# A change to a kernel

A Trainium2 kernel in raw Bass. Each change is traced through the code before it is run; then its result is given, and at the end why.

## The inputs

From the reference program:

~~~python
kernel_name = 'mk_sandwich_d1_jaxref_r8_9cdc19'
_drawn_inputs = setup_inputs
def setup_inputs(seed: int=0):
    np.random.seed(seed)
    _w = jnp.asarray
    def _L0_attn_setup():
        import jax, jax.numpy as jnp
        import numpy as np
        EPS = 1e-08
        def rms_norm(x, scale):
            d = x.shape[-1]
            norm = jnp.linalg.norm(x, ord=2, axis=-1, keepdims=True)
            rms = norm * d ** (-0.5)
            return scale * (x / (rms + EPS))
        key = jax.random.key(seed)
        ks = jax.random.split(key, 4)
        B, N, C, H = (2, 256, 128, 16)
        hd = C // H
        x = jax.random.normal(ks[0], (B, N, C), dtype=jnp.float32)
        Wqkv = jax.random.normal(ks[1], (C, 3 * C), dtype=jnp.float32) * C ** (-0.5)
        Wproj = jax.random.normal(ks[2], (C, C), dtype=jnp.float32) * C ** (-0.5)
        bproj = jnp.zeros((C,), dtype=jnp.float32)
        q_scale = jnp.ones((hd,), dtype=jnp.float32)
        k_scale = jnp.ones((hd,), dtype=jnp.float32)
        return {'x': x, 'Wqkv': Wqkv, 'Wproj': Wproj, 'bproj': bproj, 'q_scale': q_scale, 'k_scale': k_scale}
    _L0_attn_in = _L0_attn_setup()
    def _L0_ffn_setup():
        import jax, jax.numpy as jnp
        import numpy as np
        E, K = (8, 2)
        DM, DE = (128, 352)
        B, S = (1, 256)
        EPS = 1e-06
        def _rmsnorm(x, w):
            var = jnp.mean(jnp.square(x), axis=-1, keepdims=True)
            return x * jax.lax.rsqrt(var + EPS) * w
        key = jax.random.key(seed)
        kx, kg, k1, k2, k3 = jax.random.split(key, 5)
        def kaiming_uniform(k, shape, fan_in):
            bound = 1.0 / np.sqrt(fan_in)
            return jax.random.uniform(k, shape, jnp.float32, -bound, bound)
        return {'x': jax.random.normal(kx, (B, S, DM), jnp.float32), 'gate_w': kaiming_uniform(kg, (E, DM), DM), 'rms_w': jnp.ones((DM,), jnp.float32), 'W1': kaiming_uniform(k1, (E, DE, DM), DE * DM), 'W2': kaiming_uniform(k2, (E, DE, DM), DE * DM), 'W3': kaiming_uniform(k3, (E, DM, DE), DM * DE)}
    _L0_ffn_in = _L0_ffn_setup()
    _d = {'L0_attn_x': _L0_attn_in['x'], 'L0_attn_Wqkv': _L0_attn_in['Wqkv'], 'L0_attn_Wproj': _L0_attn_in['Wproj'], 'L0_attn_bproj': _L0_attn_in['bproj'], 'L0_attn_q_scale': _L0_attn_in['q_scale'], 'L0_attn_k_scale': _L0_attn_in['k_scale'], 'L0_ffn_gate_w': _L0_ffn_in['gate_w'], 'L0_ffn_rms_w': _L0_ffn_in['rms_w'], 'L0_ffn_W1': _L0_ffn_in['W1'], 'L0_ffn_W2': _L0_ffn_in['W2'], 'L0_ffn_W3': _L0_ffn_in['W3']}
    _x0 = _d['L0_attn_x']
    _d['L0_attn_x'] = jax.random.normal(jax.random.fold_in(jax.random.key(seed), 1), (4, 512, 128), dtype=_x0.dtype)
    del _x0
    return _d
def setup_inputs(seed=0):
    import zlib
    import numpy as np
    out = dict(_drawn_inputs(seed))
    spreads = {'L0_attn_bproj': (0.0, 0.1),
     'L0_attn_q_scale': (1.0, 0.2),
     'L0_attn_k_scale': (1.0, 0.2),
     'L0_ffn_rms_w': (1.0, 0.6)}
    factors = {'L0_ffn_gate_w': 47.621, 'L0_ffn_W1': 44.297, 'L0_ffn_W2': 43.579, 'L0_ffn_W3': 43.438}
    for name, (base, spread) in spreads.items():
        noise = np.random.default_rng([zlib.crc32(name.encode()), seed]).standard_normal(out[name].shape)
        drawn = base * np.exp(spread * noise) if base else spread * noise
        out[name] = jnp.asarray(drawn.astype(out[name].dtype))
    for name, factor in factors.items():
        out[name] = (out[name] * factor).astype(out[name].dtype)
    return out
~~~

## The kernel

This version passes the check below. Parts that the changes do not touch are left out, as marked.

~~~python
import concourse.bass as bass
from concourse import mybir
from contextlib import ExitStack
F32 = mybir.dt.float32
F16 = mybir.dt.float16
U32 = mybir.dt.uint32
ALU = mybir.AluOpType
ACT = mybir.ActivationFunctionType
AX = mybir.AxisListType
P = 128
B, N, C = 4, 512, 128
T = N // P
H, HD = 16, 8
G = H // 4
E, DE = 8, 352
PARTS = [(0, 128), (128, 128), (256, 96)]
TILES = E * len(PARTS)
# ... lines 18 to 33 stand in the diff
def spread(ap, axis, n):
    shape = list(ap.shape)
    shape[axis] = n
# ... lines 37 to 46 stand in the diff
        self.eng, self.sem, self.b, self.per, self.n = eng, sem, b, per, 0
    def do(self, instruction):
        self.n += 1
        assert self.n <= self.per
        instruction.then_inc(self.sem, 1)
    def wait(self):
        self.eng.wait_ge(self.sem, self.b * self.per + self.n)
def layers(nc, x, wqkv, wproj, bproj, q_scale, k_scale, gate_wT, rms_w, w1T, w2T, w3T, out):
    with ExitStack() as ctx:
        def sb(name, shape, dt=F32):
            return ctx.enter_context(nc.sbuf_tensor(name, shape, dt))
        def sem(name):
            return ctx.enter_context(nc.semaphore(name))
        stream = sb("stream", [P, B * T, C])
# ... lines 61 to 63 left out
        rms_sb = sb("rms_sb", [P, C])
# ... lines 65 to 72 left out
        gw_hi = sb("gw_hi", [P, E], F16)
        gw_lo = sb("gw_lo", [P, E], F16)
# ... lines 75 to 81 stand in the diff
        shift0 = sb("shift0", [P, 1])
        shift = sb("shift", [P, 1])
        held_dve = sb("held_dve", [P, 1])
        warm = sb("warm", [P, 1])
        held_pool = sb("held_pool", [P, 1])
        stats = sb("stats", [P, T, 6])
        moments = sb("moments", [P, T, 2])
        var_eps = sb("var_eps", [P, T])
        rstd = sb("rstd", [P, T])
        xn = sb("xn", [P, T, C])
        xnT = sb("xnT", [P, N])
        qkv = sb("qkv", [P, T, 3 * C])
# ... lines 94 to 99 stand in the diff
        qn = sb("qn", [P, T * H, HD])
        kn = sb("kn", [P, T, H * HD])
# ... lines 102 to 104 left out
        v_ext = sb("v_ext", [P, T * H, 32])
# ... lines 106 to 114 left out
        p_moments = sb("p_moments", [P, T, 2])
        p_var = sb("p_var", [P, T])
# ... lines 117 to 126 stand in the diff
        top = sb("top", [P, T, E])
        top_at = sb("top_at", [P, T, E], U32)
        top_no = sb("top_no", [P, T, 2])
        gap = sb("gap", [P, T])
        e2 = sb("e2", [P, T])
        e_sum = sb("e_sum", [P, T])
        e_inv = sb("e_inv", [P, T])
# ... lines 134 to 141 stand in the diff
        hid = sb("hid", [P, HR, N])
        acc = sb("acc", [P, T, C])
        f_stats = sb("f_stats", [P, T, 6])
        f_moments = sb("f_moments", [P, T, 2])
        f_var = sb("f_var", [P, T])
        f_rstd = sb("f_rstd", [P, T])
        fn = sb("fn", [P, T, C])
        result = sb("result", [P, T, C])
        bank = [ctx.enter_context(nc.psum_tensor(f"bank{i}", [P, N], F32)) for i in range(8)]
        o_bank, misc = bank[2], bank[7]
# ... lines 152 to 156 left out
        def down_banks(att):
            return bank[6:7] if att is not None else [bank[6], bank[1]]
        s_wqkv = sem("wqkv_in")
        s_x0, s_x, s_small, s_attn_w, s_ffn_w, s_w3 = (
            sem(n) for n in ("x0_in", "x_in", "small_in", "attn_w_in", "ffn_w_in", "w3_in"))
        s_id0, s_ident, s_ident16, s_const, s_vzero = (
            sem(n) for n in ("ident_zero", "ident", "ident16", "constants", "v_zero"))
        s_c = sem("constant_steps")
        s_split = sem("weights_split")
        s_full, s_free = sem("misc_full"), sem("misc_free")
        s_prep = sem("prep_steps")
        s_var, s_rstd = sem("prep_var"), sem("prep_rstd")
        s_xn, s_msq, s_rms = sem("xn_ready"), sem("msq_ready"), sem("rms_ready")
        s_qkn, s_high = sem("qk_normed"), sem("high_parts")
        s_stack, s_v = sem("stack_ready"), sem("v_ready")
        s_qk, s_exp, s_pv, s_o, s_attn = (
            sem(n) for n in ("scores_done", "probs_done", "pv_done", "o_copied", "attn_steps"))
        s_post, s_pvar, s_prstd, s_y = (
            sem(n) for n in ("post_steps", "post_var", "post_rstd", "y_ready"))
        s_ms = sem("mean_square_steps")
# ... lines 177 to 190 stand in the diff
            return ap[:, bass.ds(b * T + t, 1), :].rearrange("p a c -> p (a c)")
        def batch_of(ap, b):
            if isinstance(b, int):
                return ap[:, b, :]
# ... lines 195 to 207 stand in the diff
            sp.dma_start(stream[:, 0:T, :], rows[:, 0:T, :]).then_inc(s_x0, 16)
            sp.dma_start(wqkv_sb[:, :], wqkv).then_inc(s_wqkv, 16)
            sp.dma_start(qs_sb[:, :], q_scale).then_inc(s_small, 16)
# ... lines 211 to 216 left out
            sp.dma_start(w_raw[:, 0, :], w1T).then_inc(s_ffn_w, 16)
            sp.dma_start(w_raw[:, 1, :], w2T).then_inc(s_ffn_w, 16)
            for i, (first, rows_i) in enumerate(PARTS):
# ... lines 220 to 238 stand in the diff
                               base=0, pattern=[[-1, P]], channel_multiplier=1).then_inc(s_ident, 1)
            pool.iota(expert_no[:, :], [[1, E]], base=0, channel_multiplier=0,
                      allow_small_or_imprecise_dtypes=True).then_inc(s_const, 1)
            pool.memset(v_ext[:, :, :], 0.0).then_inc(s_vzero, 1)
# ... lines 243 to 280 stand in the diff
            pe.wait_ge(s_wqkv, 16)
            pe.wait_ge(s_ident16, 1)
            def fill(uses, name):
# ... lines 284 to 286 left out
                if not isinstance(n, int) or n > 0:
                    pe.wait_ge(s_free, n)
            def transposes(dst, src, what):
# ... lines 290 to 296 stand in the diff
                    pe.wait_ge(s_xn, prep + 1)
                    fill(uses, name)
                    ins = transposes(misc, lambda t: xn[:, t, :], ident)
# ... lines 300 to 329 left out
                elif name == "yT":
                    pe.wait_ge(s_y, att + 1)
                    fill(uses, name)
                    for s in range(2):
                        for t in range(T):
                            at = s * N + t * P
# ... lines 336 to 350 stand in the diff
                    n = 4 * u + j
                    if n >= len(banks):
                        pe.wait_ge(s_exp, b * 4 * UNITS + n - len(banks) + 1)
# ... lines 354 to 358 left out
            def weighted(b, u):
# ... lines 360 to 369 left out
                ins.then_inc(s_pv, 1)
            def expand(b, k, which, y_b, banks):
                e, i = divmod(k, len(PARTS))
                at, rows = e * DE + PARTS[i][0], PARTS[i][1]
                dst, done, used = banks[k % len(banks)], (s_up, s_gate)[which], (s_act, s_hid)[which]
                pe.wait_ge(used, upto(b * TILES + k + 1 - len(banks)))
                hi, lo = (w[:, which, at:at + rows] for w in (w_hi, w_lo))
                pe.matmul(dst[0:rows, :], hi, y_b[:, 0:N], start=True, stop=False)
                pe.matmul(dst[0:rows, :], hi, y_b[:, N:2 * N], start=False, stop=False)
                pe.matmul(dst[0:rows, :], lo, y_b[:, 0:N], start=False, stop=True).then_inc(done, 1)
            def contract(b, k, banks):
                e, i = divmod(k, len(PARTS))
                rows = PARTS[i][1]
                pe.wait_ge(s_hid, upto(b * TILES + k + 1))
                if i == 0:
                    pe.wait_ge(s_comb, upto(b * E + e + 1 - len(banks)))
                for t in range(T):
                    ins = pe.matmul(banks[e % len(banks)][:, t * C:(t + 1) * C], hid[0:rows, k % HR, t * P:(t + 1) * P],
# ... lines 388 to 412 stand in the diff
                        expand(ffn, s, 0, y_ffn, up_banks)
                        expand(ffn, s, 1, y_ffn, g_banks)
                    if att is not None and s < UNITS:
                        scores(att, s, 1, s_banks)
                    if att is not None and 1 <= s <= UNITS:
# ... lines 418 to 438 stand in the diff
                act.wait_ge(s_full, uses[name] + 1)
                act.activation(dst, src, ACT.Copy).then_inc(s_free, 1)
            def misc_use(name, uses, att, prep):
                misc = misc_bank(name, att)
# ... lines 443 to 458 left out
            def high_parts(b):
                act.wait_ge(s_qkn, b + 1)
                for dst, src in ((stack[:, 0, :, 0, :, :], qn), (stack[:, 1, :, :, 0, :], kw)):
                    ins = act.activation(dst, spread(src[:, :, :].rearrange("p n (a c) -> p n a c", a=1), 2, 2),
                                         ACT.Copy)
                ins.then_inc(s_high, 1)
# ... lines 465 to 479 left out
            def tanh(b, k):
                rows = PARTS[k % len(PARTS)][1]
# ... lines 482 to 519 stand in the diff
            c.do(v.scalar_tensor_tensor(out=qks[:, :], in0=qs_sb[:, :], scalar=HD ** -0.5, in1=ks_sb[:, :],
                                        op0=ALU.mult, op1=ALU.mult))
# ... lines 522 to 528 left out
            c.do(v.tensor_scalar(shift0[:, :], qks_max[:, :], -float(HD), SAFE, ALU.mult, ALU.add))
            c.wait()
# ... lines 531 to 537 stand in the diff
                    c.do(v.tensor_copy(gw_hi[:, :], gw[:, :]))
                    c.wait()
# ... lines 540 to 552 left out
            def normalised(st, dst, src, mom, r):
                for t in range(T):
                    st.do(v.tensor_scalar(dst(t), src(t), mom[:, t, 0:1], r[:, t:t + 1],
                                          ALU.subtract, ALU.mult))
            def prep_ln(b):
                st = Steps(dve, s_prep, b, PREP_STEPS)
                dve.wait_ge(s_x if some(b) else s_x0, 16)
                moments_of(st, lambda t: tile_of(stream, b, t), stats, moments, var_eps, s_var)
                return st
            def prep_xn(b, st):
                dve.wait_ge(s_rstd, b + 1)
                for t in range(T):
                    ins = v.tensor_scalar(xn[:, t, :], tile_of(stream, b, t), moments[:, t, 0:1],
                                          rstd[:, t:t + 1], ALU.subtract, ALU.mult)
                    if t < T - 1:
                        st.do(ins)
                st.wait()
                ins.then_inc(s_xn, 1)
            def prep_squares(b, st, uses):
                dve.wait_ge(s_free, uses["qkv3"] + 1)
                st.do(v.tensor_tensor(squares[:, :, :], qkv[:, :, 0:2 * C], qkv[:, :, 0:2 * C], ALU.mult))
# ... lines 574 to 582 stand in the diff
                st.wait()
                by_head = inv[:, :].rearrange("p (t h a) -> p t h a", t=T, a=1)
                for dst, first, h0 in ((qn[:, :, :].rearrange("p (t h) c -> p t h c", t=T), 0, 0),
                                       (kn[:, :, :].rearrange("p t (h c) -> p t h c", c=HD), C, H)):
                    st.do(v.tensor_tensor(dst, qkv[:, :, first:first + C].rearrange("p t (h c) -> p t h c", c=HD),
                                          spread(by_head[:, :, h0:h0 + H, :], 3, HD), ALU.mult))
                st.wait()
                v.tensor_tensor(kw[:, :, :].rearrange("p (t h) c -> p t (h c)", t=T), kn[:, :, :],
                                spread(qks[:, :].rearrange("p (a n) -> p a n", a=1), 1, T),
                                ALU.mult).then_inc(s_qkn, 1)
            def prep_low(b, st):
                dve.wait_ge(s_high, b + 1)
                q2 = spread(qn[:, :, :].rearrange("p n (a c) -> p n a c", a=1), 2, 2)
                k2 = spread(kw[:, :, :].rearrange("p n (a c) -> p n a c", a=1), 2, 2)
                q_hi, q_lo = stack[:, 0, :, 0, :, :], stack[:, 0, :, 1, :, :]
                k_hi, k_lo = stack[:, 1, :, :, 0, :], stack[:, 1, :, :, 1, :]
# ... lines 599 to 605 stand in the diff
                v.reciprocal(recip[:, :, :], view[:, :, :, HD]).then_inc(s_attn, 1)
                dve.wait_ge(s_attn, b * G + g + 1)
                v.tensor_tensor(attn[:, :, 32 * g:32 * g + 32].rearrange("p t (j c) -> p t j c", c=HD),
# ... lines 609 to 615 stand in the diff
                v.tensor_tensor(z[:, :, :], misc[:, :].rearrange("p (t c) -> p t c", t=T),
                                spread(bproj_sb[:, :].rearrange("p (a c) -> p a c", a=1), 1, T),
                                ALU.add).then_inc(s_free, 1)
                dve.wait_ge(s_free, uses["proj"] + 1)
# ... lines 620 to 649 stand in the diff
                dve.wait_ge(s_free, uses["logits"] + 1)
                st.do(v.tensor_copy(held_dve[:, :], half[:, 0:1]))
                for t in range(T):
# ... lines 653 to 663 stand in the diff
                st.do(v.reciprocal(e_inv[:, :], e_sum[:, :]))
                st.wait()
# ... lines 666 to 669 left out
                for n, dst in enumerate((w_a, w_b)):
                    for t in range(T):
# ... lines 672 to 681 stand in the diff
                dve.wait_ge(s_hid, upto(b * TILES + k - 1))
# ... lines 683 to 688 left out
                v.tensor_tensor(hid[0:rows, k % HR, :], act2[0:rows, k % 2, :],
                                banks[k % len(banks)][0:rows, :], ALU.mult).then_inc(s_hid, 1)
# ... lines 691 to 731 stand in the diff
                        if s == PREP_LN:
                            st_prep = prep_ln(prep)
# ... lines 734 to 745 left out
                    if att is not None:
                        if s >= 5 and s % T == 1 and s // T <= G:
                            o_norm(att, s // T - 1, uses)
                        if s == POST_Z:
# ... lines 750 to 766 stand in the diff
# ... lines 767 to 790 left out
~~~

## The check

Each version is built for the chip and then run in the instruction-level simulator with its race detector on. The run must end, and the outputs must be finite and agree with the reference within bounds. A version can fail by a data race, a semaphore race, a deadlock, NaN or inf, wrong values, a read of memory that it has not written, or a refusal by the build. The simulator fills memory that was never written with NaN and refuses most reads of bytes that still belong to an earlier tile.

## Change 1, to the kernel above

~~~diff
--- before.py
+++ after.py
@@ -18,16 +18,20 @@
 UNITS = G * T
 SLOTS = TILES
 SAFE = 80.0
+MAGIC = 0x5F3759DF
 LN_EPS, QK_EPS, FFN_EPS = 1e-5, 1e-8, 1e-6
-MISC = {1: ["xT"], 2: ["qkv0"], 3: ["qkv1"], 4: ["qkv2"], 5: ["oT0", "qkv3"], 9: ["oT1"], 13: ["oT2"],
-        16: ["stack0"], 17: ["oT3", "stack1"], 18: ["aT", "stack2"], 19: ["proj", "stack3"],
-        22: ["yT"], 23: ["logits"]}
-PREP_LN, PREP_XN, PREP_SQUARES, PREP_NORM, PREP_LOW = 0, 1, 6, 12, 14
-POST_Z, POST_X1, POST_XIN, POST_Y, POST_TOP = 19, 20, 21, 22, 23
+MISC = {0: ["logits"], 4: ["xT"], 5: ["oT0", "qkv0"], 6: ["qkv1"], 7: ["qkv2"], 8: ["qkv3"], 9: ["oT1"],
+        13: ["oT2"], 17: ["oT3", "stack0"], 18: ["aT", "stack1"], 19: ["proj", "stack2"], 20: ["stack3"],
+        23: ["yT"]}
+PREP_LN, PREP_XN, PREP_SQUARES, PREP_NORM, PREP_HIGH, PREP_LOW = 3, 4, 9, 11, 13, 15
+POST_Z, POST_X1, POST_V, POST_Y = 19, 20, 21, 22
+ROUTE, FINAL = 2, 1
+CUT = 3
 PREP_USES = ["xT", "qkv0", "qkv1", "qkv2", "qkv3", "stack0", "stack1", "stack2", "stack3"]
 ALL_USES = [name for slot in sorted(MISC) for name in MISC[slot]]
 POST_USES = [name for name in ALL_USES if name not in PREP_USES]
 N_PREP, N_ALL = len(PREP_USES), len(ALL_USES)
+assert ALL_USES[0] == "logits"
 CREDIT = 3
 def upto(n):
     return n + CREDIT
@@ -37,10 +41,12 @@
     return ap.broadcast_to(shape)
 class Uses:
     def __init__(self, b, prep):
-        self.alone = b is None
-        self.base = 0 if b is None else b * N_ALL + N_PREP
+        self.b, self.alone = b, b is None
+        self.base = 0 if b is None else b * N_ALL + N_PREP - 1
         self.names = PREP_USES if b is None else ALL_USES if prep else POST_USES
     def __getitem__(self, name):
+        if isinstance(self.b, int) and self.b == B:
+            return self.base - N_PREP + self.names.index(name)
         return self.base + self.names.index(name)
 class Steps:
     def __init__(self, eng, sem, b, per):
@@ -75,7 +81,8 @@
         ident = sb("ident", [P, P])
         ident16 = sb("ident16", [P, P], F16)
         expert_no = sb("expert_no", [P, E])
-        half = sb("half", [P, T * 2 * H])
+        half = sb("half", [P, 1])
+        magic = sb("magic", [P, T * 2 * H], U32)
         neg_half = sb("neg_half", [P, T])
         qks_neg = sb("qks_neg", [P, H * HD])
         qks_max = sb("qks_max", [P, 1])
@@ -94,6 +101,8 @@
         squares = sb("squares", [P, T, 2 * C])
         ssq = sb("ssq", [P, T * 2 * H])
         msq = sb("msq", [P, T * 2 * H])
+        guess = sb("guess", [P, 2, T * 2 * H], U32)
+        newton = sb("newton", [P, 5, T * 2 * H])
         rms = sb("rms", [P, T * 2 * H])
         rms_eps = sb("rms_eps", [P, T * 2 * H])
         inv = sb("inv", [P, T * 2 * H])
@@ -117,10 +126,10 @@
         p_rstd = sb("p_rstd", [P, T])
         x1 = sb("x1", [P, T, C])
         xin = sb("xin", [P, T, C])
-        xin_ms = sb("xin_ms", [P, 3, T])
+        xin_ms = sb("xin_ms", [P, 4, T])
         y_rstd = sb("y_rstd", [P, T])
         ffn_eps = sb("ffn_eps", [P, T])
-        y = sb("y", [P, T, C])
+        yv = sb("yv", [P, T, C])
         y_split = sb("y_split", [P, 2, T, C], F16)
         yT = sb("yT", [P, B, 2 * N], F16)
         logit = sb("logit", [P, T, E])
@@ -134,8 +143,7 @@
         w_top = sb("w_top", [P, 2, T])
         w_a = sb("w_a", [P, T, E])
         w_b = sb("w_b", [P, T, E])
-        route = sb("route", [P, B, T * E])
-        route_now = sb("route_now", [P, T * E])
+        route = sb("route", [P, T * E])
         th = sb("th", [P, 2, N])
         act2 = sb("act2", [P, 2, N])
         HR = 3
@@ -177,14 +185,20 @@
         s_gap, s_e2 = sem("gap_ready"), sem("e2_ready")
         s_up, s_gate, s_tanh, s_act, s_hid, s_dn, s_comb = (
             sem(n) for n in ("up_done", "gate_done", "tanh_done", "act_done", "hid_done", "down_done", "combined"))
-        s_route_now = sem("route_now")
+        s_route, s_yv, s_yrstd, s_yhigh = sem("route_steps"), sem("yv_ready"), sem("y_rstd"), sem("y_high")
+        s_fpool = sem("final_pool_steps")
         s_fin, s_fvar, s_frstd, s_result, s_out = (
             sem(n) for n in ("final_steps", "final_var", "final_rstd", "result_ready", "out_written"))
         block = ctx.enter_context(nc.Block())
         def misc_bank(name, att):
-            if att is None and name != "xT":
+            if att is None and name not in ("xT", "logits"):
                 return bank[int(name[-1]) + (4 if name.startswith("stack") else 0)]
             return misc
+        def uses_of(att, prep, slots):
+            return Uses(B, True) if att is None else Uses(att, prep is not None)
+        def wanted(name, att, ffn, prep):
+            stage = ffn if name == "logits" else prep if name in PREP_USES else att
+            return stage is not None
         def tile_of(ap, b, t):
             if isinstance(b, int):
                 return ap[:, b * T + t, :]
@@ -195,13 +209,15 @@
             return ap[:, bass.ds(b, 1), :].rearrange("p a n -> p (a n)")
         def some(b):
             return not isinstance(b, int) or b > 0
-        def iterations(eng, run):
-            run(None, None, 0)
-            run(0, None, 1)
+        def iterations(start, run, eng):
+            start()
+            run(0, None, 1, None, range(SLOTS))
+            run(1, 0, 2, None, range(CUT))
             with eng.Fori(1, B - 1) as b:
-                run(b, b - 1, b + 1)
-            run(B - 1, B - 2, None)
-            run(None, B - 1, None)
+                run(b, b - 1, b + 1, None, range(CUT, SLOTS))
+                run(b + 1, b, None, b - 1, range(CUT))
+            run(B - 1, B - 2, None, None, range(CUT, SLOTS))
+            run(None, B - 1, None, B - 2, range(SLOTS))
         @block.sync
         def _(sp):
             rows = x.rearrange("b (t p) c -> p (b t) c", p=P)
@@ -220,19 +236,21 @@
                 sp.dma_start(w3[0:rows_i, :, i, :],
                              w3T[:, first:first + rows_i, :].rearrange("e p m -> p e m")).then_inc(s_w3, 16)
             def store(b):
-                sp.wait_ge(s_result, b + 1)
+                sp.wait_ge(s_result, upto(b + 1))
                 dst = out[b] if isinstance(b, int) else out[bass.ds(b, 1)].rearrange("a n c -> (a n) c")
                 sp.dma_start(dst.rearrange("(t p) c -> p t c", p=P), result[:, :, :]).then_inc(s_out, 16)
-            def run(att, ffn, prep):
-                if ffn is not None:
-                    store(ffn)
-            iterations(sp, run)
+            def run(att, ffn, prep, end, slots):
+                if end is not None:
+                    store(end)
+            iterations(lambda: None, run, sp)
+            store(B - 1)
             sp.wait_ge(s_out, upto(16 * B))
         @block.gpsimd
         def _(pool):
             pool.memset(ident[:, :], 0.0).then_inc(s_id0, 1)
             pool.memset(neg_half[:, :], -0.5).then_inc(s_const, 1)
             pool.memset(half[:, :], 0.5).then_inc(s_const, 1)
+            pool.memset(magic[:, :], MAGIC + 1).then_inc(s_const, 1)
             pool.memset(ffn_eps[:, :], FFN_EPS).then_inc(s_const, 1)
             pool.wait_ge(s_id0, 1)
             pool.affine_select(out=ident[:, :], in_=ident[:, :], compare_op=ALU.not_equal, fill=1.0,
@@ -243,38 +261,60 @@
             pool.wait_ge(s_vzero, 1)
             pool.memset(v_ext[:, :, HD:HD + 1], 1.0).then_inc(s_vzero, 1)
             pool.wait_ge(s_vzero, 2)
-            pool.wait_ge(s_const, 4)
+            pool.wait_ge(s_const, 5)
             def norm_power(b, ready, done, src, dst, n, of):
                 pool.wait_ge(ready, b * of + n + 1)
                 pool.tensor_tensor(dst[:, :], src[:, :], neg_half[:, :], ALU.pow).then_inc(done, 1)
-            def run(att, ffn, prep):
-                if prep is not None:
+            def prep_v(b, uses):
+                if some(b):
+                    pool.wait_ge(s_pv, b * UNITS)
+                pool.wait_ge(s_free, uses["qkv3"] + 1)
+                pool.tensor_tensor(held_pool[:, :], half[:, 0:1], half[:, 0:1], ALU.mult)
+                for t in range(T):
+                    ins = pool.tensor_copy(v_ext[:, t * H:(t + 1) * H, 0:HD],
+                                           qkv[:, t, 2 * C:3 * C].rearrange("p (h c) -> p h c", c=HD))
+                ins.then_inc(s_v, 1)
+            def post(b):
+                for n in range(2):
+                    norm_power(b, s_pvar, s_prstd, p_var, p_rstd, n, 2)
+                st = Steps(pool, s_ms, b, 4)
+                pool.wait_ge(s_prstd, b * 2 + 2)
+                st.do(pool.tensor_tensor(xin_ms[:, 0, :], p_rstd[:, :], p_rstd[:, :], ALU.mult))
+                st.wait()
+                st.do(pool.tensor_tensor(xin_ms[:, 1, :], xin_ms[:, 0, :], p_moments[:, :, 1], ALU.mult))
+                st.wait()
+                st.do(pool.tensor_tensor(xin_ms[:, 2, :], xin_ms[:, 1, :], ffn_eps[:, :], ALU.add))
+                st.wait()
+                st.do(pool.tensor_tensor(xin_ms[:, 3, :], xin_ms[:, 2, :], neg_half[:, :], ALU.pow))
+                st.wait()
+                pool.tensor_tensor(y_rstd[:, :], xin_ms[:, 3, :], p_rstd[:, :], ALU.mult).then_inc(s_yrstd, 1)
+            def final(b):
+                st = Steps(pool, s_fpool, b, T + 1)
+                norm_power(b, s_fvar, s_frstd, f_var, f_rstd, 0, 1)
+                pool.wait_ge(s_frstd, b + 1)
+                pool.tensor_tensor(held_pool[:, :], half[:, 0:1], half[:, 0:1], ALU.mult)
+                for t in range(T):
+                    st.do(pool.tensor_scalar(fn[:, t, :], acc[:, t, :], f_moments[:, t, 0:1],
+                                             f_rstd[:, t:t + 1], ALU.subtract, ALU.mult))
+                pool.wait_ge(s_out, upto(16 * b))
+                st.wait()
+                st.do(pool.tensor_tensor(held_pool[:, :], half[:, 0:1], half[:, 0:1], ALU.mult))
+                for t in range(T):
+                    ins = pool.tensor_tensor(result[:, t, :], fn[:, t, :], tile_of(stream, b, t), ALU.add)
+                ins.then_inc(s_result, 1)
+            def start():
+                norm_power(0, s_var, s_rstd, var_eps, rstd, 0, 1)
+                prep_v(0, Uses(None, True))
+            def run(att, ffn, prep, end, slots):
+                if FINAL in slots and end is not None:
+                    final(end)
+                if PREP_LN in slots and prep is not None:
                     norm_power(prep, s_var, s_rstd, var_eps, rstd, 0, 1)
-                    pool.wait_ge(s_msq, prep + 1)
-                    pool.tensor_tensor(rms[:, :], msq[:, :], half[:, :], ALU.pow).then_inc(s_rms, 1)
-                    if some(prep):
-                        pool.wait_ge(s_pv, prep * UNITS)
-                    pool.wait_ge(s_free, Uses(att, True)["qkv3"] + 1)
-                    pool.tensor_tensor(held_pool[:, :], half[:, 0:1], half[:, 0:1], ALU.mult)
-                    for t in range(T):
-                        ins = pool.tensor_copy(v_ext[:, t * H:(t + 1) * H, 0:HD],
-                                               qkv[:, t, 2 * C:3 * C].rearrange("p (h c) -> p h c", c=HD))
-                    ins.then_inc(s_v, 1)
-                if att is not None:
-                    for n in range(2):
-                        norm_power(att, s_pvar, s_prstd, p_var, p_rstd, n, 2)
-                    st = Steps(pool, s_ms, att, 3)
-                    pool.wait_ge(s_prstd, att * 3 + 2)
-                    st.do(pool.tensor_tensor(xin_ms[:, 0, :], p_rstd[:, :], p_rstd[:, :], ALU.mult))
-                    st.wait()
-                    st.do(pool.tensor_tensor(xin_ms[:, 1, :], xin_ms[:, 0, :], p_moments[:, :, 1], ALU.mult))
-                    st.wait()
-                    st.do(pool.tensor_tensor(xin_ms[:, 2, :], xin_ms[:, 1, :], ffn_eps[:, :], ALU.add))
-                    st.wait()
-                    pool.tensor_tensor(y_rstd[:, :], xin_ms[:, 2, :], neg_half[:, :], ALU.pow).then_inc(s_prstd, 1)
-                if ffn is not None:
-                    norm_power(ffn, s_fvar, s_frstd, f_var, f_rstd, 0, 1)
-            iterations(pool, run)
+                    prep_v(prep, Uses(att, True))
+                if POST_Z in slots and att is not None:
+                    post(att)
+            iterations(start, run, pool)
+            final(B - 1)
         @block.tensor
         def _(pe):
             pe.wait_ge(s_ident, 1)
@@ -290,7 +330,7 @@
                 for t in range(T):
                     ins = pe.transpose(dst[:, t * P:(t + 1) * P], src(t), what[:, :])
                 return ins
-            def misc_use(name, uses, att, prep):
+            def misc_use(name, uses, att, prep, y_ffn=None):
                 misc = misc_bank(name, att)
                 misc16 = misc[:, :].bitcast(F16)
                 if name == "xT":
@@ -336,15 +376,12 @@
                             ins = pe.transpose(misc16[:, at:at + P], y_split[:, s, t, :], ident16[:, :])
                 elif name == "logits":
                     fill(uses, name)
-                    now = batch_of(yT, att)
                     for t in range(T):
                         for i, (s, w) in enumerate(((0, gw_hi), (0, gw_lo), (1, gw_hi), (1, gw_lo))):
                             at = s * N + t * P
-                            ins = pe.matmul(misc[:, t * E:(t + 1) * E], yT_static(at), w[:, :],
+                            ins = pe.matmul(misc[:, t * E:(t + 1) * E], y_ffn[:, at:at + P], w[:, :],
                                             start=i == 0, stop=i == 3)
                 ins.then_inc(s_full, 1)
-            def yT_static(at):
-                return y_now[:, at:at + P]
             def scores(b, u, pair, banks):
                 g, m = divmod(u, T)
                 for j in (2 * pair, 2 * pair + 1):
@@ -388,25 +425,22 @@
                                     w3[0:rows, e, i, :], start=i == 0 and t == 0,
                                     stop=i == len(PARTS) - 1, skip_group_check=True)
                 ins.then_inc(s_dn, 1)
-            def run(att, ffn, prep):
-                nonlocal y_now
-                if att is None and ffn is None:
-                    uses = Uses(None, True)
-                    for name in PREP_USES:
-                        misc_use(name, uses, None, prep)
-                    return
-                uses = Uses(att, prep is not None) if att is not None else None
+            def start():
+                for name in PREP_USES:
+                    misc_use(name, Uses(None, True), None, 0)
+                pe.wait_ge(s_free, N_PREP)
+            def run(att, ffn, prep, end, slots):
+                uses = uses_of(att, prep, slots)
                 s_banks, g_banks, d_banks = score_banks(ffn), gate_banks(att), down_banks(att)
-                if att is not None:
-                    before = Uses(att - 1, True) if some(att) else Uses(None, True)
-                    pe.wait_ge(s_free, before["stack3"] + 1)
-                    y_now = batch_of(yT, att)
                 if ffn is not None:
                     y_ffn = batch_of(yT, ffn)
-                    if att is None:
-                        pe.wait_ge(s_free, Uses(ffn, False)["yT"] + 1)
-                        pe.wait_ge(s_exp, B * 4 * UNITS)
-                for s in range(SLOTS):
+                    if 0 in slots:
+                        pe.wait_ge(s_free, uses["logits"])
+                else:
+                    y_ffn = None
+                if att is None:
+                    pe.wait_ge(s_exp, B * 4 * UNITS)
+                for s in slots:
                     if att is not None and s < UNITS:
                         scores(att, s, 0, s_banks)
                     if ffn is not None:
@@ -418,21 +452,20 @@
                         weighted(att, s - 1)
                     if ffn is not None and s >= 1:
                         contract(ffn, s - 1, d_banks)
-                    if att is not None:
-                        if ffn is None and s == UNITS + 1:
-                            pe.wait_ge(s_attn_w, 48)
-                            pe.wait_ge(s_split, 4)
-                            pe.wait_ge(s_w3, 48)
-                        for name in MISC.get(s, ()):
-                            if name in uses.names:
-                                misc_use(name, uses, att, prep)
-                if ffn is not None:
-                    contract(ffn, SLOTS - 1, d_banks)
-            y_now = None
-            iterations(pe, run)
+                    elif end is not None and s == 0:
+                        contract(end, SLOTS - 1, down_banks(0))
+                    if ffn is None and s == UNITS + 1:
+                        pe.wait_ge(s_attn_w, 48)
+                        pe.wait_ge(s_split, 4)
+                        pe.wait_ge(s_w3, 48)
+                    for name in MISC.get(s, ()):
+                        if wanted(name, att, ffn, prep):
+                            misc_use(name, uses, att, prep, y_ffn)
+            iterations(start, run, pe)
+            contract(B - 1, SLOTS - 1, down_banks(None))
         @block.scalar
         def _(act):
-            act.wait_ge(s_const, 4)
+            act.wait_ge(s_const, 5)
             act.activation(warm[:, :], half[:, 0:1], ACT.Exp)
             act.wait_ge(s_c, 6)
             def copy_out(uses, name, dst, src):
@@ -482,38 +515,44 @@
                 act.wait_ge(s_up, b * TILES + k + 1)
                 act.wait_ge(s_act, upto(b * TILES + k - 1))
                 act.activation(th[0:rows, k % 2, :], up_banks[k % 2][0:rows, :], ACT.Tanh, scale=0.5).then_inc(s_tanh, 1)
-            def run(att, ffn, prep):
-                if att is None and ffn is None:
-                    for name in PREP_USES:
-                        if name == "stack0":
-                            high_parts(prep)
-                        misc_use(name, Uses(None, True), None, prep)
-                    return
-                uses = Uses(att, prep is not None) if att is not None else None
+            def y_high(b):
+                act.wait_ge(s_yrstd, b + 1)
+                act.wait_ge(s_yv, b + 1)
+                for t in range(T):
+                    ins = act.activation(y_split[:, 0, t, :], yv[:, t, :], ACT.Copy, scale=y_rstd[:, t:t + 1])
+                ins.then_inc(s_yhigh, 1)
+            def start():
+                for name in PREP_USES:
+                    if name == "stack0":
+                        high_parts(0)
+                    misc_use(name, Uses(None, True), None, 0)
+            def run(att, ffn, prep, end, slots):
+                uses = uses_of(att, prep, slots)
                 s_banks = score_banks(ffn)
-                for s in range(SLOTS):
+                for s in slots:
                     if att is not None and s < UNITS:
                         exps(att, s, 0, s_banks)
                     if ffn is not None:
                         tanh(ffn, s)
                     if att is not None and s < UNITS:
                         exps(att, s, 1, s_banks)
-                    if prep is not None and s == PREP_NORM + 1:
+                    if prep is not None and s == PREP_HIGH:
                         high_parts(prep)
                     if att is not None and s >= 4 and s % T == 0 and s // T <= G:
                         o_copy(att, s // T - 1, uses)
-                    if att is not None:
-                        for name in MISC.get(s, ()):
-                            if name in uses.names:
-                                misc_use(name, uses, att, prep)
-                        if s == SLOTS - 1:
-                            act.wait_ge(s_gap, att + 1)
-                            act.activation(e2[:, :], gap[:, :], ACT.Exp).then_inc(s_e2, 1)
-            iterations(act, run)
+                    if att is not None and s == POST_Y:
+                        y_high(att)
+                    for name in MISC.get(s, ()):
+                        if wanted(name, att, ffn, prep):
+                            misc_use(name, uses, att, prep)
+                    if ffn is not None and s == ROUTE:
+                        act.wait_ge(s_gap, ffn + 1)
+                        act.activation(e2[:, :], gap[:, :], ACT.Exp).then_inc(s_e2, 1)
+            iterations(start, run, act)
         @block.vector
         def _(dve):
             v = dve
-            for start in (s_act, s_hid, s_dn, s_comb, s_out):
+            for start in (s_act, s_hid, s_dn, s_comb, s_out, s_result):
                 dve.sem_inc(start, CREDIT)
             c = Steps(dve, s_c, 0, 100)
             dve.wait_ge(s_small, 32)
@@ -531,7 +570,7 @@
             c.do(v.tensor_scalar(shift[:, :], shift0[:, :], 0.0, None, ALU.min))
             dve.wait_ge(s_ident, 1)
             v.tensor_copy(ident16[:, :], ident[:, :]).then_inc(s_ident16, 1)
-            dve.wait_ge(s_const, 4)
+            dve.wait_ge(s_const, 5)
             def split_weights(n):
                 if n == 0:
                     dve.wait_ge(s_ffn_w, 48)
@@ -574,9 +613,28 @@
                 st.wait()
                 st.do(v.reduce_sum(ssq[:, :], squares[:, :, :].rearrange("p t (h c) -> p (t h) c", c=HD), AX.X))
                 st.wait()
-                v.tensor_scalar(msq[:, :], ssq[:, :], 1.0 / HD, None, ALU.mult).then_inc(s_msq, 1)
+                st.do(v.tensor_scalar(msq[:, :], ssq[:, :], 1.0 / HD, None, ALU.mult))
+                st.wait()
+                st.do(v.tensor_scalar(guess[:, 0, :], msq[:, :].bitcast(U32), 1, 0xFFFFFFFF,
+                                      ALU.logical_shift_right, ALU.bitwise_xor))
+                st.wait()
+                st.do(v.tensor_copy(held_dve[:, :], half[:, 0:1]))
+                st.do(v.tensor_tensor(guess[:, 1, :], guess[:, 0, :], magic[:, :], ALU.add))
+                st.wait()
             def prep_norm(b, st):
-                dve.wait_ge(s_rms, b + 1)
+                root = guess[:, 1, :].bitcast(F32)
+                for n in range(3):
+                    st.do(v.tensor_tensor(newton[:, 0, :], msq[:, :], root, ALU.mult))
+                    st.wait()
+                    st.do(v.scalar_tensor_tensor(out=newton[:, 1, :], in0=newton[:, 0, :], scalar=-0.5,
+                                                 in1=root, op0=ALU.mult, op1=ALU.mult))
+                    st.wait()
+                    st.do(v.scalar_tensor_tensor(out=newton[:, 2 + n, :], in0=newton[:, 1, :], scalar=1.5,
+                                                 in1=root, op0=ALU.add, op1=ALU.mult))
+                    st.wait()
+                    root = newton[:, 2 + n, :]
+                st.do(v.tensor_tensor(rms[:, :], msq[:, :], root, ALU.mult))
+                st.wait()
                 st.do(v.tensor_scalar(rms_eps[:, :], rms[:, :], QK_EPS, None, ALU.add))
                 st.wait()
                 st.do(v.reciprocal(inv[:, :], rms_eps[:, :]))
@@ -599,7 +657,7 @@
                 st.do(v.tensor_tensor(q_lo, q2, q_hi, ALU.subtract))
                 v.tensor_tensor(k_lo, k2, k_hi, ALU.subtract).then_inc(s_stack, 1)
                 assert st.n == PREP_STEPS, st.n
-            PREP_STEPS = 9 + 3 + 2 + 2 + 2 + 1
+            PREP_STEPS = (2 * T + 1) + (T - 1) + 6 + (3 * 3 + 2 + 1 + 2) + 1
             def o_norm(b, g, uses):
                 dve.wait_ge(s_full, uses[f"oT{g}"] + 1)
                 view = misc[:, :].rearrange("p (t j c) -> p t j c", t=T, c=32)
@@ -609,7 +667,8 @@
                                 view[:, :, :, 0:HD],
                                 spread(recip[:, :, :].rearrange("p t (j a) -> p t j a", a=1), 3, HD),
                                 ALU.mult).then_inc(s_free, 1)
-            POST_STEPS = 3 + (2 * 2 + 2 + 2) * T + (T + 1) + (2 * T + 1) + (4 + 2 * T + 1)
+            POST_STEPS = 2 * (2 * T + 1) + 3 * T
+            ROUTE_STEPS = 1 + T + 1 + T + 1 + 4 + 2 * T + 1
             def post_z(b, uses):
                 st = Steps(dve, s_post, b, POST_STEPS)
                 dve.wait_ge(s_full, uses["proj"] + 1)
@@ -620,30 +679,31 @@
                 moments_of(st, lambda t: z[:, t, :], p_stats, p_moments, p_var, s_pvar)
                 return st
             def post_x1(b, st):
-                dve.wait_ge(s_prstd, 3 * b + 1)
+                dve.wait_ge(s_prstd, 2 * b + 1)
                 normalised(st, lambda t: zn[:, t, :], lambda t: z[:, t, :], p_moments, p_rstd)
                 st.wait()
                 for t in range(T):
                     st.do(v.tensor_tensor(x1[:, t, :], tile_of(stream, b, t), zn[:, t, :], ALU.add))
                 st.wait()
                 moments_of(st, lambda t: x1[:, t, :], p_stats, p_moments, p_var, s_pvar)
-            def post_xin(b, st):
-                dve.wait_ge(s_prstd, 3 * b + 2)
-                normalised(st, lambda t: xin[:, t, :], lambda t: x1[:, t, :], p_moments, p_rstd)
+            def post_v(b, st):
+                for t in range(T):
+                    ins = v.scalar_tensor_tensor(out=yv[:, t, :], in0=x1[:, t, :],
+                                                 scalar=p_moments[:, t, 0:1], in1=rms_sb[:, :],
+                                                 op0=ALU.subtract, op1=ALU.mult)
+                ins.then_inc(s_yv, 1)
                 for t in range(T):
                     st.do(v.tensor_copy(tile_of(stream, b, t), x1[:, t, :]))
+                assert st.n == POST_STEPS, st.n
             def post_y(b, st):
-                dve.wait_ge(s_prstd, 3 * b + 3)
-                st.wait()
-                for t in range(T):
-                    st.do(v.scalar_tensor_tensor(out=y[:, t, :], in0=xin[:, t, :], scalar=y_rstd[:, t:t + 1],
-                                                 in1=rms_sb[:, :], op0=ALU.mult, op1=ALU.mult))
-                st.wait()
-                st.do(v.tensor_copy(y_split[:, 0, :, :], y[:, :, :]))
-                st.wait()
-                v.tensor_tensor(y_split[:, 1, :, :], y[:, :, :], y_split[:, 0, :, :],
-                                ALU.subtract).then_inc(s_y, 1)
-            def post_top(b, st, uses):
+                dve.wait_ge(s_yhigh, b + 1)
+                for t in range(T):
+                    ins = v.scalar_tensor_tensor(out=y_split[:, 1, t, :], in0=yv[:, t, :],
+                                                 scalar=y_rstd[:, t:t + 1], in1=y_split[:, 0, t, :],
+                                                 op0=ALU.mult, op1=ALU.subtract)
+                ins.then_inc(s_y, 1)
+            def router(b, uses):
+                st = Steps(dve, s_route, b, ROUTE_STEPS)
                 dve.wait_ge(s_full, uses["logits"] + 1)
                 v.tensor_copy(logit[:, :, :], misc[:, 0:T * E].rearrange("p (t e) -> p t e", t=T)
                               ).then_inc(s_free, 1)
@@ -653,11 +713,14 @@
                     st.do(v.max(top[:, t, :], logit[:, t, :]))
                 st.wait()
                 v.tensor_tensor(gap[:, :], top[:, :, 1], top[:, :, 0], ALU.subtract).then_inc(s_gap, 1)
+                st.do(v.tensor_copy(held_dve[:, :], half[:, 0:1]))
                 for t in range(T):
                     st.do(v.max_index(top_at[:, t, :], top[:, t, :], logit[:, t, :]))
                 st.wait()
                 st.do(v.tensor_copy(top_no[:, :, :], top_at[:, :, 0:2]))
-            def post_route(b, st):
+                for t in range(T):
+                    v.tensor_scalar(xin[:, t, :], x1[:, t, :], p_moments[:, t, 0:1], p_rstd[:, t:t + 1],
+                                    ALU.subtract, ALU.mult)
                 dve.wait_ge(s_e2, b + 1)
                 st.do(v.tensor_scalar(e_sum[:, :], e2[:, :], 1.0, None, ALU.add))
                 st.wait()
@@ -672,10 +735,9 @@
                         st.do(v.tensor_scalar(dst[:, t, :], expert_no[:, :], top_no[:, t, n:n + 1],
                                               w_top[:, n, t:t + 1], ALU.is_equal, ALU.mult))
                 st.wait()
-                st.do(v.tensor_tensor(batch_of(route, b), w_a[:, :, :].rearrange("p t e -> p (t e)"),
+                st.do(v.tensor_tensor(route[:, :], w_a[:, :, :].rearrange("p t e -> p (t e)"),
                                       w_b[:, :, :].rearrange("p t e -> p (t e)"), ALU.add))
-                assert st.n == POST_STEPS, st.n
-                st.wait()
+                assert st.n == ROUTE_STEPS, st.n
             def hidden(b, k, banks):
                 rows = PARTS[k % len(PARTS)][1]
                 dve.wait_ge(s_tanh, b * TILES + k + 1)
@@ -691,41 +753,41 @@
             def combine(b, e, banks):
                 dve.wait_ge(s_dn, upto(b * TILES + (e + 1) * len(PARTS)))
                 if e == 0:
-                    dve.wait_ge(s_route_now, b + 1)
+                    dve.wait_ge(s_route, (b + 1) * ROUTE_STEPS)
+                    dve.wait_ge(s_result, upto(b))
                 else:
                     dve.wait_ge(s_comb, upto(b * E + e))
                 for t in range(T):
                     before = xin if e == 0 else acc
                     ins = v.scalar_tensor_tensor(out=acc[:, t, :],
                                                  in0=banks[e % len(banks)][:, t * C:(t + 1) * C],
-                                                 scalar=route_now[:, t * E + e:t * E + e + 1],
+                                                 scalar=route[:, t * E + e:t * E + e + 1],
                                                  in1=before[:, t, :], op0=ALU.mult, op1=ALU.add)
                 ins.then_inc(s_comb, 1)
-            FIN_STEPS = 9 + 4
+            FIN_STEPS = 2 * T + 1
             def final(b):
                 dve.wait_ge(s_comb, upto((b + 1) * E))
+                dve.wait_ge(s_result, upto(b))
                 st = Steps(dve, s_fin, b, FIN_STEPS)
                 moments_of(st, lambda t: acc[:, t, :], f_stats, f_moments, f_var, s_fvar)
-                dve.wait_ge(s_frstd, b + 1)
-                normalised(st, lambda t: fn[:, t, :], lambda t: acc[:, t, :], f_moments, f_rstd)
-                st.wait()
-                dve.wait_ge(s_out, upto(16 * b))
-                for t in range(T):
-                    ins = v.tensor_tensor(result[:, t, :], fn[:, t, :], tile_of(stream, b, t), ALU.add)
-                ins.then_inc(s_result, 1)
-            def run(att, ffn, prep):
-                if att is None and ffn is None:
-                    st = prep_ln(prep)
-                    prep_xn(prep, st)
-                    prep_squares(prep, st, Uses(None, True))
-                    prep_norm(prep, st)
-                    prep_low(prep, st)
-                    return
-                uses = Uses(att, prep is not None) if att is not None else None
-                if ffn is not None:
-                    v.tensor_copy(route_now[:, :], batch_of(route, ffn)).then_inc(s_route_now, 1)
+                assert st.n == FIN_STEPS
+            def start():
+                st = prep_ln(0)
+                prep_xn(0, st)
+                prep_squares(0, st, Uses(None, True))
+                prep_norm(0, st)
+                prep_low(0, st)
+            st_prep = st_post = None
+            def run(att, ffn, prep, end, slots):
+                nonlocal st_prep, st_post
+                uses = uses_of(att, prep, slots)
                 g_banks, d_banks = gate_banks(att), down_banks(att)
-                for s in range(SLOTS):
+                for s in slots:
+                    if end is not None and s == FINAL:
+                        combine(end, E - 1, down_banks(0))
+                        final(end)
+                    if ffn is not None and s == ROUTE:
+                        router(ffn, uses)
                     if ffn is not None and s >= 4 and (s - 4) % len(PARTS) == 0:
                         combine(ffn, (s - 4) // len(PARTS), d_banks)
                     if prep is not None:
@@ -750,17 +812,13 @@
                             st_post = post_z(att, uses)
                         elif s == POST_X1:
                             post_x1(att, st_post)
-                        elif s == POST_XIN:
-                            post_xin(att, st_post)
+                        elif s == POST_V:
+                            post_v(att, st_post)
                         elif s == POST_Y:
                             post_y(att, st_post)
-                        elif s == POST_TOP:
-                            post_top(att, st_post, uses)
-                            post_route(att, st_post)
-                if ffn is not None:
-                    combine(ffn, E - 1, d_banks)
-                    final(ffn)
-            iterations(dve, run)
+            iterations(start, run, dve)
+            combine(B - 1, E - 1, down_banks(None))
+            final(B - 1)
 def kernel(L0_attn_x, L0_attn_Wqkv, L0_attn_Wproj, L0_attn_bproj, L0_attn_q_scale, L0_attn_k_scale,
            L0_ffn_gate_w, L0_ffn_rms_w, L0_ffn_W1, L0_ffn_W2, L0_ffn_W3):
     import numpy as np
~~~

### Trace

1. The hunks in order.
- Constants: new slot table, `logits` in slot 0, `CUT = 3`.
- `Uses`: base lowered by 1, special case for `b == B`.
- Buffers: `half` shrinks; `magic`, `guess` (U32), `newton`, `yv` added; `route` holds one batch.
- Semaphores: `s_route`, `s_yv`, `s_yrstd`, `s_yhigh`, `s_fpool` added; `misc_bank` keeps `logits` in bank 7.
- `iterations`: all runs but the first and the last are cut at slot 3, and each gains `end`.
- SP: stores follow `end`; `s_result` carries the credit.
- Pool: five constants; the `pow` for `rms` goes; `final` writes `fn`, `result`.
- PE: `logits` reads `y_ffn`; the `stack3` wait goes; `contract(end, 23)` moves to slot 0.
- ACT: `y_high` writes `y_split[:, 0]`; `e2` moves to slot 2.
- DVE: integer guess plus Newton steps; `post_v`, `post_y`, `router`; `combine(end, 7)` and `final(end)` in slot 1.

2. Do the use numbers stay contiguous? `N_ALL` = 17, `N_PREP` = 9. `start` takes 0 to 8. For att 0 the base is 8; `logits` (8) is not wanted, `xT` = 9, `yT` = 24. For att 1 the base is 25 = `logits`. For att 3 the base is 59 and the eight post uses end with `yT` = 66. `Uses(B, True)["logits"]` = 76 − 9 = 67. No number is skipped or repeated.

3. Do the step counts meet their asserts? Prep: 9 + 3 + 6 + (9 + 2 + 1 + 2) + 1 = 33 = `PREP_STEPS`. Post: 18 + 4 + 4 + 4 = 30. Route: 1 + 4 + 1 + 4 + 1 + 4 + 8 + 1 = 24; two of the four middle steps lie in omitted lines, and the old total 62 = 18 + 21 + 10 + 13 requires them. Pool `final` has 5 = T + 1, `post` has 4. `s_const`: four memsets and the iota give 5. All agree.

4. The removed `stack3` wait. For att 0, `pe.wait_ge(s_free, N_PREP)` replaces it. For later batches `pe.wait_ge(s_free, uses["logits"])` in slot 0 (25, 42, 59, 67) covers both `stack3` and the `yT` copy that `y_ffn` reads.

5. The integer guess, first run in `start()` through `prep_squares(0)`. Take `msq` = 1.0, bits 0x3F800000. The shift gives 0x1FC00000 and the xor gives `guess[:, 0]` = 0xE03FFFFF; the Trainium skill, "DVE: scalar operands, raw-bit mode, write accounting and state across instructions", states that shifts and xor are exact in raw-bit mode. The add that follows is `v.tensor_tensor(guess[:, 1, :], guess[:, 0, :], magic[:, :], ALU.add)` with `magic` = 0x5F3759E0. The true sum is 0x13F7759DF = 5,359,753,695, above 2^32 = 4,294,967,296. The intended 0x3F7759DF appears only if the add wraps modulo 2^32. Does it? The Trainium skill, "VectorE: DVE Perf Modes", states that this engine computes in fp32 and converts integer operands. By that statement, 5.36e9 would be formed as a float and written to a U32 element that cannot hold it. This holds for every element, since `msq >> 1` is always below `MAGIC`. The exact wrapping 32-bit add is described for GpSimd only, in the Trainium skill, "GPSIMD Engine Reference". How an out-of-range float is written as U32 the skill does not say.

6. The cases of that conversion. Clamped to 0xFFFFFFFF, `root = guess[:, 1, :].bitcast(F32)` is a NaN pattern, and `newton[:, 0, :] = msq * root` is NaN in `prep_norm(0)`; it passes to `rms`, `inv`, `qn`, `kw` and every output. Written as 0, `root` stays 0, `rms` = 0, `inv` = 1/1e-8 = 1e8, and the 16-bit high parts or the exponentials overflow to inf. Only a conversion that drops the high bit leaves a usable guess, since fp32 rounding there is 512 units of the bit pattern. The pages cited describe no wrapping integer add for this engine, so a non-finite value in batch 0 is the expected result.

7. Bank 6 in the loop. With att set, `down_banks` has length 1. `contract(1, 0)` waits `s_comb >= upto(8 + 0 + 1 - 1)` = 11, which is 8 combines, including `combine(0, 7)` in slot 1. That wait orders the overwrite.

8. Bank 6 in the last run, `run(None, 3, None, 2, ...)`. In slot 0 `contract(2, 23, down_banks(0))` finishes its sum in bank 6; `combine(2, 7, down_banks(0))` reads it in DVE slot 1 and makes combine number 24. In PE slot 1 `contract(3, 0, d_banks)` has two banks and writes `banks[0]` = bank 6 with `start=True`. Its wait is `upto(24 + 0 + 1 - 2)`, 23 combines only. Its other wait, `s_hid >= upto(73)`, needs `hidden(3, 0)`. The call of `hidden` is in omitted lines; no call follows the loop, so k = 23 is reached by slot 23, which points to k = 0 in slot 0, ahead of `combine(2, 7)`. The waits in `expand(3, 1, ...)` ask for at most 73 on `s_hid` and 72 on `s_act`, and `s_free` 67 predates the run. In the old code the combine stood before `hidden(3, 0)` and `final` waited for it. Now no printed line orders the PE write against the DVE read of bank 6: a race, met only in the final run.

9. `acc`, `fn`, `result`, `route`. `combine(b, 0)` and DVE `final(b)` wait `s_result >= upto(b)`, so Pool has finished reading `acc` and `f_moments`. Pool waits `s_out >= upto(16 * b)` before writing `result`. `router(ffn)` rewrites `route` in slot 2, after `final(end)` waited `s_comb >= upto((b + 1) * E)`. `combine(b, 0)` reads `route` and `xin` behind `s_route >= 24(b + 1)`, whose last increment follows the `xin` writes on the same engine.

10. The y path. `y_rstd` = `p_rstd · (ms + eps)^-0.5` and `yv` = `(x1 − mean) · rms_w`, whose product equals the old `y`. ACT waits `s_yrstd` and `s_yv`; `post_y` waits `s_yhigh`, which also carries Pool's `p_rstd` write to `router`. `post_v` lost its `s_prstd` wait; whether `p_moments` is waited for depends on `moments_of`, which is omitted.

11. Deadlock. Pool runs `norm_power`, `prep_v` (`s_pv` 16·prep, reached in slot 16), `post`, then `final(end)` behind `s_fvar` from DVE slot 1. DVE slot 1 needs PE slot 0, which needs the previous `hidden(·, 23)`. ACT slot 2 waits `s_gap`, raised early in `router`, whose `logits` come from PE slot 0. Each wait points backward.

12. Weighing. Two faults stand. The overflowing U32 add is met first, on every schedule, in batch 0's preparation, and most likely yields NaN at the first Newton multiply. The bank 6 race lies in the last run and would be the report if the conversion wrapped or the run carried on past the NaN. A refusal of the 0xFFFFFFFF immediate is possible but nothing printed requires it. The forecast is NaN, with the data race second.

Verdict before the run: it produces NaN or inf (chance of passing: 4 in 100).

### Result

The version failed with a data race.

~~~text
PsumBankConflict: PSUM bank conflict (core 0): PE WRITE(bank5) and the earlier DVE READ(bank5) both use PSUM bank 5, partitions 0-31, and nothing orders them: the earlier instruction is DVE instruction #703 and engine PE is only synchronized with DVE instructions through #701.
Prior Instruction I-4985 : DVE TensorTensor wait:S[down_done]>=72 out=[dt.float32@hid_set+1024:[[1536, 96], [1, 512]]] in=[dt.float32@act2_set+512:[[1024, 96], [1, 512]], dt.float32@bank5_set:[[512, 96], [1, 512]]] op=AluOpType.mult  update:S[hid_done]++1
Current Instruction I-2248 :  PE Matmult wait:S[hid_done]>=74 out=[dt.float32@bank5_set:[[512, 128], [1, 512]]] in=[dt.float16@yT_set+3072:[[4096, 128], [1, 512]], dt.float16@w_hi_set+2816:[[5632, 128], [1, 128]]] start_tensor_calc=True stop_tensor_calc=False tile_size=(128, 128) tile_position=(0, 0) 
~~~

## Trying a fix

The current instruction, the PE `Matmult`, reads `yT` at 3072 (batch 3) and `w_hi` at 2816, so it is the gate half of `expand(3, 0, 1, ...)`. Its `hid_done` wait of 74 is 72 + 0 + 1 - 2 + 3: two gate banks, 71 hidden tiles. The prior instruction, the DVE `TensorTensor` with 96 rows, is `hidden(2, 23)`, tile number 72, reading bank 5. The old PE run ended with `contract(ffn, SLOTS - 1, d_banks)`, which waited for that tile. The change moved it behind slot 0's `expand`. The last run thus needs a wait for all 72 tiles before its first `expand`; only there do the bank counts grow. The same slip stands in `contract(3, 0)` on bank 6: 23 combines waited for, 24 needed, as step 8 found. Bounding its count below by the earlier batches' combines closes that.

~~~diff
--- before.py
+++ after.py
@@ -420,5 +420,5 @@
                 pe.wait_ge(s_hid, upto(b * TILES + k + 1))
                 if i == 0:
-                    pe.wait_ge(s_comb, upto(b * E + e + 1 - len(banks)))
+                    pe.wait_ge(s_comb, upto(b * E + max(e + 1 - len(banks), 0)))
                 for t in range(T):
                     ins = pe.matmul(banks[e % len(banks)][:, t * C:(t + 1) * C], hid[0:rows, k % HR, t * P:(t + 1) * P],
@@ -441,4 +441,5 @@
                 if att is None:
                     pe.wait_ge(s_exp, B * 4 * UNITS)
+                    pe.wait_ge(s_hid, upto(ffn * TILES))
                 for s in slots:
                     if att is not None and s < UNITS:
~~~

PE now holds the last run until `s_hid` is 75, which `hidden(2, 23)` likely supplies in DVE's earlier slot 23. `contract(3, 0)` waits for `s_comb` 27, supplied by `combine(2, 7)`, whose own input `contract(2, 23)` stands before it. No cycle appears, and one-bank runs keep their counts. The main risk is the U32 add of steps 5 and 6. Chance of passing: 66 in 100.

The patched version passed the check.

The run confirms that both reported and counted overlaps are ordered in the simulator; the patched version was not run on a chip. No run tested the `s_comb` hunk alone. The patch cures the fault. "Before its first `expand`" asks too much: only the gate half, `expand(3, 0, 1, ...)`, needs tile 72. The new wait also holds the up half, giving up its overlap with `hidden(2, 23)`; clamping the gate wait inside `expand` would spare that.

## Why change 1 failed

The rule is in the message and in the Trainium skill, "PSUM — Partial Sum Buffer": two engines on one bank and quadrant need a semaphore order. On a chip the overlap can raise `PSUM_COLLISION` or spoil gate values (not run).

The short wait in `expand` also stands in the kernel before the change. What protected it was the `s_hid` wait inside the trailing `contract(ffn, SLOTS - 1, d_banks)`, which stood ahead of every `expand` of the next run.

The U32 add remains in the passing version.

The trace in hindsight. Step 6 went wrong: "a non-finite value in batch 0 is the expected result". Step 5 had left open how the overflow is written, yet step 12 ranked this guess above a race traced in printed lines. The patched version keeps the add and passes, so the simulator yields a usable guess; its behaviour on a chip is not run and stays open. Step 12 was also wrong that the bank 6 race would be the report if the guess survived: the report is the race on bank 5, which it did not list.

Step 8 found the right mechanism, a bank list that grows when `att` is None, and its bank 6 count is correct. It checked `expand(3, 1, ...)` only against bank 6 and never visited `expand(3, 0, 1, ...)`. Step 1 noted "`contract(end, 23)` moves to slot 0" without listing the `s_hid` wait that moved with it. That wait, `gate_banks(att)` taking `att`, and `k + 1 - len(banks)` going negative were printed; the bank number and the body of `gate_banks` were not. That it gives two banks in the last run is worked back from the 74 in the message; that it gives one bank before that is inferred.

To carry over. When a trailing call moves into the next iteration, list the waits it carried and recheck each instruction now issued before it. Where a bank list changes length between iterations, evaluate waits of the form `k + 1 - len(banks)` at each k below `len(banks)` against the bank's last reader under the previous list, for every such list.
